# A change to a kernel

A Trainium2 kernel in Tile. Each change is traced through the code before it is run; then its result is given, and at the end why.

## The inputs

From the reference program:

~~~python
kernel_name = 'mk_conv_preact_d4_conv_nchw32_7c7f18'
~~~

The reference program's inputs, by name, type and shape:

~~~text
x: float32 [16, 32, 128, 128]
L0_conv_W2: float32 [128, 32]
L0_conv_b2: float32 [128]
L0_conv_W1: float32 [128, 32, 2]
L0_conv_b1: float32 [128]
L1_conv_weight: float32 [32, 32, 3, 3]
L2_conv_weights1: float32 [32, 32, 32, 32]
L3_conv_conv1_w: float32 [32, 160, 3, 3]
L3_conv_conv1_b: float32 [32]
L3_conv_conv2_w: float32 [32, 32, 3, 3]
L3_conv_conv2_b: float32 [32]
L3_conv_conv3_w: float32 [32, 32, 3, 3]
L3_conv_conv3_b: float32 [32]
L3_conv_conv4_w: float32 [32, 32, 3, 3]
L3_conv_conv4_b: float32 [32]
L3_conv_conv5_w: float32 [32, 32, 3, 3]
L3_conv_conv5_b: float32 [32]
L3_conv_conv6_w: float32 [32, 32, 3, 3]
L3_conv_conv6_b: float32 [32]
L3_conv_conv7_w: float32 [32, 32, 3, 3]
L3_conv_conv7_b: float32 [32]
L3_conv_deconv1_w: float32 [32, 32, 2, 2]
L3_conv_deconv1_b: float32 [32]
L3_conv_deconv2_w: float32 [32, 32, 2, 2]
L3_conv_deconv2_b: float32 [32]
L3_conv_deconv3_w: float32 [32, 32, 2, 2]
L3_conv_deconv3_b: float32 [32]
~~~

## The kernel

This version passes the check below. Parts that the changes do not touch are left out, as marked.

~~~python
import copy
from contextlib import ExitStack
import concourse.bass as bass
import concourse.tile as tile
from concourse import bass_isa, mybir
F32 = mybir.dt.float32
F16 = mybir.dt.float16
I32 = mybir.dt.int32
AF = mybir.ActivationFunctionType
ALU = mybir.AluOpType
AX = mybir.AxisListType
PSUM = bass.MemoryType.PSUM
B, C, H, W = 16, 32, 128, 128
# ... lines 14 to 17 left out
PW = W + 4
PADDED = PW * PW
# ... lines 20 to 51 left out
    p1 = ps.tile([128, 512], F32, name="acc")
# ... lines 53 to 59 left out
    p2 = ps.tile([128, 512], F32, name="acc")
# ... lines 61 to 65 left out
    both = keep.tile([128, 2, n], F32, name=name)
# ... lines 67 to 69 left out
def stage0(nc, tc, keep, cst, x, xs, w0, b1, b2, x1):
# ... lines 71 to 73 left out
    KIND = {F: 1, I: 2, G: 3, O: 0}
    SWAPPED = (I, G)
    with ExitStack() as ctx:
        sm = ctx.enter_context(tc.tile_pool(name="s0_sm", bufs=1))
        stat0 = sm.tile([128, NG, 32, 6], F32, name="stat0")
        mv = sm.tile([128, NG, 2], F32, name="mv0")
        with tc.tile_pool(name="s0_ld", bufs=4) as ld, tc.tile_pool(name="s0_ps", bufs=2, space=PSUM) as ps:
# ... lines 81 to 90 left out
        wr = sm.tile([128, 12, 32], F32, name="wr")
# ... lines 92 to 97 left out
        bias = sm.tile([128, 4], F32, name="bias2")
# ... lines 99 to 113 left out
        xp = ctx.enter_context(tc.tile_pool(name="s0_x", bufs=2))
        rp = ctx.enter_context(tc.tile_pool(name="s0_r", bufs=3))
        gp = ctx.enter_context(tc.tile_pool(name="s0_g", bufs=2))
        def flat(t, g):
            return t[:, g].rearrange("p t h -> p (t h)")
        def load(ch):
            steps = slice(T * ch * H, T * (ch + 1) * H)
            xn = xp.tile([128, NG, T, H], F32, name="xn")
# ... lines 122 to 153 left out
        xn, res = load(0)
# ... lines 155 to 157 left out
        with tc.tile_pool(name="s0_gps", bufs=1, space=PSUM) as gps:
# ... lines 159 to 194 left out
            waiting, before = [], None
            for ch in range(NT):
                n = rows(ch)
                following = load(ch + 1) if ch + 1 < NT else None
                for s in range(2 * T):
# ... lines 200 to 213 left out
                    if s >= T or ch:
                        at = (ch, res, s // 2 - T // 2, 0) if s >= T else (ch - 1, previous, s // 2, 1)
                        add(*at, s % 2)
                        if s % 2:
                            waiting.append(at)
# ... lines 219 to 224 left out
                    elif waiting:
# ... lines 226 to 241 left out
            for at in waiting:
# ... lines 243 to 250 left out
        with tc.tile_pool(name="s0_ps2", bufs=2, space=PSUM) as ps:
# ... lines 252 to 256 left out
    p = ps.tile([128, 512], F32, name="acc")
# ... lines 258 to 261 left out
def by_rows(nc, tile, dram, store=False):
    for j in range(4):
        part = tile[32 * j : 32 * j + 32]
        rows = bass.AP(dram.tensor, dram.offset + j * dram.ap[0][0], [list(v) for v in dram.ap[1:]])
        if store:
            nc.sync.dma_start(rows, part)
        else:
            nc.sync.dma_start(part, rows)
def jc_rows(t, b, half, at=0, rows=16):
    first = t.offset + b * CHW + (64 * half + at) * W
    return bass.AP(t.tensor, first, [[16 * W, 4], [HW, C], [1, rows * W]])
class Weave:
    def __init__(self, work):
# ... lines 275 to 277 left out
        self.draining = self.alone = False
        self.stretch = 1.0
        self.finished, self.count, self.put_off, self.for_act, self.ends = -1, 0, [], [], {}
    def later(self, us, step):
        self.count += 1
        v = self.base + us * self.stretch, self.count, step
        self.put_off.append(v)
        return v
# ... lines 286 to 299 left out
    def done(self, v):
        if v in self.put_off or v in self.for_act:
            self.run(v)
# ... lines 303 to 310 left out
    def step(self):
        v = self.pending or next(self.work, None)
        self.pending, wait, us = None, 0.0, 0.0
# ... lines 314 to 317 left out
        elif isinstance(v, tuple) and v[0] == "done":
# ... lines 319 to 321 left out
            wait = 2.0 * late if self.draining else end - self.now + 0.3
# ... lines 323 to 354 left out
        us = w.step()
# ... lines 356 to 362 left out
    last = {}
    for i in nc.cur_bb.bb.instructions[start:]:
        if i.engine in last:
# ... lines 366 to 371 left out
        last[i.engine] = i
# ... lines 373 to 375 left out
SUMMED = ("summed",)
def rest(nc, tc, cst, sel16, bias, m1, r1, a, d, out):
    with ExitStack() as ctx:
        sm = ctx.enter_context(tc.tile_pool(name="s1_sm", bufs=1))
        stat = sm.tile([128, B, 8, 6], F32, name="stat2")
        with tc.tile_pool(name="s1_ps0", bufs=2, space=PSUM) as ps:
            first = Differences(nc, sm, ps, cst, sel16, m1, r1, a["adder_w"], d, stat)
        bg = ctx.enter_context(tc.tile_pool(name="b_ps", bufs=4, space=PSUM))
        after = After(nc, tc, "left", sm, bg, cst, bias, a, d, stat, out)
        weave = after.weave = Weave(after.work(range(NG - 1)))
        start = len(nc.cur_bb.bb.instructions)
        with ExitStack() as front:
            first.run(tc, front, weave)
        keep_order(nc, tc, start)
# ... lines 390 to 396 stand in the diff
        drain(weave, end.weave)
class Differences:
    R = 64
    P = W + 2
    def __init__(self, nc, sm, ps, cst, sel16, m1, r1, w, d, stat):
        self.nc, self.sel16, self.d, self.stat = nc, sel16, d, stat
        P = self.P
# ... lines 404 to 409 left out
        top = sm.tile([128, 1], F32, name="top")
        nc.vector.tensor_reduce(top, qw, AX.X, ALU.max, apply_absolute_value=True)
# ... lines 412 to 423 left out
        taps = sm.tile([128, 8], F32, name="taps")
# ... lines 425 to 428 left out
        p = ps.tile([128, 512], F32, name="acc")
# ... lines 430 to 441 left out
        self.ring = [sm.tile([128, 8, P], F16, name=f"qt{i}") for i in range(2)]
# ... lines 443 to 445 left out
        for row in (0, H + 1):
# ... lines 447 to 455 left out
        self.nc.scalar.activation(t, t, AF.Identity, bias=self.shift[:, b : b + 1], scale=self.r128[:, b : b + 1])
# ... lines 457 to 462 left out
        flat = qt.rearrange("p r w -> p (r w)")
        nc.vector.tensor_scalar(flat, flat, -127.0, 127.0, ALU.max, ALU.min)
        first = q_d.offset + (b * C * (H + 2) + 64 * (i // 2) + 8 * (i % 2) + 1) * P
        to = bass.AP(q_d.tensor, first, [[16 * P, 4], [(H + 2) * P, C], [1, 8 * P]])
# ... lines 467 to 471 left out
        first = q_d.offset + (b * C * (H + 2) + self.R * half) * P
        whole = bass.AP(q_d.tensor, first, [[0, 4], [(H + 2) * P, C], [1, (self.R + 2) * P]])
# ... lines 474 to 494 left out
        self.weave.pe, self.weave.dve = start + 2.6, start + 5.6
# ... lines 496 to 509 left out
        kh, kw = tap // 3, tap % 3
# ... lines 511 to 521 left out
        self.weave.pe = max(self.weave.pe, self.weave.now) + 0.45
# ... lines 523 to 530 left out
    def run(self, tc, ctx, weave):
        nc, R, P = self.nc, self.R, self.P
        self.weave = weave
        self.xp = ctx.enter_context(tc.tile_pool(name="s1_x", bufs=2, side="right"))
# ... lines 535 to 537 left out
        ps = ctx.enter_context(tc.tile_pool(name="s1_ps", bufs=4, space=PSUM))
        with tc.tile_pool(name="s1_x0", bufs=4, side="right") as pool:
# ... lines 540 to 546 left out
        def sums(unit, until, last=False):
# ... lines 548 to 555 left out
        before = None
# ... lines 557 to 565 left out
                        unit["acc"] = [ps.tile([128, 512], F32, name="acc1") for _ in range(4)]
# ... lines 567 to 624 left out
    p = ps.tile([128, 512], F32, name="acc")
# ... lines 626 to 633 left out
    p = ps.tile([128, 512], F32, name="acc")
# ... lines 635 to 639 left out
def inv_sqrt_into(nc, pool, weave, out, v, n, eps):
# ... lines 641 to 646 left out
    for k in range(4):
        nc.vector.tensor_mul(t, y, y)
        nc.vector.tensor_mul(t, t, a)
        nc.vector.tensor_scalar(t, t, -0.5, 1.5, ALU.mult, ALU.add)
        nc.vector.tensor_mul(out if k == 3 else y, y, t)
# ... lines 652 to 658 stand in the diff
    def __init__(self, nc, sm, wts, deconv, conv, bd, bias, store):
        self.nc, self.bd, self.b3, self.store = nc, bd, bias, store
        self.names = deconv, conv
        self.wts = wts
        self.bias = sm.tile([128, 1], F32, name=f"b_{conv}")
    def compose(self, pool, ps):
        nc, (deconv, conv) = self.nc, self.names
        wt = replicated(nc, pool, self.wts[deconv], 4, "co_d")
        w3 = replicated(nc, pool, self.wts[conv], 9, "co_c")
        p = ps.tile([128, 512], F32, name="acc")
        yield -20.0
        for par in range(4):
# ... lines 671 to 699 left out
        p = ps.tile([128, 512], F32, name="acc")
        for j in range(4):
            nc.tensor.matmul(p[32 * j : 32 * j + 32, :1], t[:32, 24], self.bd[:32], start=True, stop=True)
        yield SUMMED
        nc.vector.tensor_add(self.bias, p[:, :1], self.b3)
    def loaded(self, pool):
        u = copy.copy(self)
# ... lines 707 to 753 stand in the diff
    PARTS[_n] = ((_t,), (0, 1, 2), _r, 0, 2, 5, -1.0)
    for _m, _u, _c in (("l", 0, 1), ("r", 2, 2)):
# ... lines 756 to 762 left out
class After:
    def __init__(self, nc, tc, side, sm, ps, cst, bias, a, d, stat, out):
        self.nc, self.tc, self.side, self.ps, self.cst, self.bias = nc, tc, side, ps, cst, bias
        self.a, self.d, self.stat, self.out = a, d, stat, out
        self.spare, self.banks = None, 0
        self.buffers = {"t_x": 4, "xm": 3, "xw": 2, "t_w": 3, "t_r": 4, "frames": 2, "gm": 3, "e_v": 3, "l_x": 2}
        store = [d["up"][i] for i in range(3)]
        self.up5 = Composed(nc, sm, a, "deconv1", "conv5", bias[:, 7:8], bias[:, 4:5], store[0])
        self.up6 = Composed(nc, sm, a, "deconv2", "conv6", bias[:, 8:9], bias[:, 5:6], store[1])
        self.up7 = Composed(nc, sm, a, "deconv3", "conv7", bias[:, 9:10], bias[:, 6:7], store[2])
    def pool(self, name, bufs=1):
        return self.tc.tile_pool(name=name, bufs=bufs, side=self.side)
# ... lines 775 to 787 left out
    def acc(self):
        self.banks += 1
        ps = self.spare if self.weave.alone and self.banks // 4 % 2 else self.ps
        return ps.tile([128, 512], F32, name="acc")
# ... lines 792 to 825 left out
    def forward(self, g):
        nc, tc, cst, d, weave = self.nc, self.tc, self.cst, self.d, self.weave
        x2, xm_d, z_d = d["x2"], d["xm"], d["z"]
        ahead = self.buffers["t_x"]
        with self.pool("t_m") as mp:
# ... lines 831 to 837 left out
            with self.pool("t_t") as tp, ExitStack() as rows:
# ... lines 839 to 875 left out
                        xm = tp.tile([128, 4, M1], F32, name="xm", bufs=self.buffers["xm"])
# ... lines 877 to 908 left out
                for n in range(10):
# ... lines 910 to 916 left out
                    if n >= 2:
                        yield -0.5
                        weave.done(ready[n - 2, 1])
                        if n >= 3:
                            weave.done(outs[n - 3])
                        yield second(n - 2)
# ... lines 923 to 929 stand in the diff
                yield from self.mixing(g, xs, wp, wt)
    def modes(self, g, b, pool, xs, steps):
        nc, weave, xm_d = self.nc, self.weave, self.d["xm"]
        xw = pool.tile([128, 16, 32], F32, name="xw", bufs=self.buffers["xw"])
        first = xm_d.offset + (4 * g + b) * 32768
        for half in range(2):
# ... lines 936 to 940 left out
        def add():
            for half in range(2):
# ... lines 943 to 945 left out
                for dst, neg in (
                    (x[:, 1:, 1:], xw[part, :0:-1, :0:-1]),
                    (x[:, 1:, 0], xw[part, :0:-1, 0]),
                    (x[:, 0, 1:], xw[part, 0, :0:-1]),
                    (x[:, 0, 0:1], xw[part, 0, 0:1]),
                ):
# ... lines 952 to 958 stand in the diff
        return w
    def mixing(self, g, xs, wp, wt):
        nc, weave, z_d = self.nc, self.weave, self.d["z"]
        zp = [self.acc() for _ in range(2)]
        zv = [z.rearrange("p (y k b) -> p y k b", k=4, b=8) for z in zp]
        for ky in range(M1):
# ... lines 965 to 973 left out
                )
            if ky % 4 == 3 and len(wt) < M1 // 4:
# ... lines 976 to 982 stand in the diff
            for y in range(2):
                dst = zs[:, half, :, :, 16 * y : 16 * y + 16].rearrange("p b k y -> p y k b")
                nc.vector.tensor_copy(dst, zv[y][:, :, :, 4 * half : 4 * half + 4])
        weave.dve += 2.0
        yield -2.5
        for half in range(2):
            for j in range(4):
# ... lines 990 to 996 stand in the diff
        ahead = self.buffers["t_r"]
        with self.pool("t_z") as zp_, self.pool("t_r", ahead) as rp:
            def rows(n):
                first = g * 4 * CHW + (4 * (n // 2) + 64 * (n % 2)) * W
                return lambda t: bass.AP(t.tensor, t.offset + first, [[HW, 128], [32 * W, 2], [1, 4 * W]])
# ... lines 1002 to 1055 left out
            for n in range(16):
                s, half = n // 2, n % 2
                pf = [self.acc() for _ in range(2)]
                for i in range(4):
                    for r in range(2):
# ... lines 1061 to 1065 left out
                            start=True,
                            stop=True,
# ... lines 1068 to 1074 stand in the diff
            take_out(*previous)
            weave.later(7.0, lambda: [load(ch, half) for ch in range(self.buffers["frames"]) for half in range(2)])
            mv = zp_.tile([128, 1, 2], F32, name="mv3")
            nc.vector.bn_aggr(mv[:, 0, :], stat.rearrange("p a b -> p (a b)"))
            yield from normalised(nc, zp_, self.ps, weave, mv, 1, cst["avg2_bc"], 1e-5, self.stats3)
            nc.vector.scalar_tensor_tensor(
                self.shift3, self.stats3[:, 0], -1.0, self.stats3[:, 1], ALU.mult, ALU.mult
            )
# ... lines 1083 to 1093 stand in the diff
            return chunk(ch), lo, hi, chunk(ch)[:, off : off + hi - lo, 2 : W + 2]
        def load(ch, half):
            t, lo, hi, v = parts(ch, half)
            nc.sync.dma_start(v, bc_view(x3, g).rearrange("p (h w) -> p h w", w=W)[:, lo:hi, :])
        def normalise(ch, half, us):
            t, lo, hi, v = parts(ch, half)
            def step():
# ... lines 1101 to 1105 left out
                own = slice(10 * half, 10 * half + 10)
                nc.scalar.copy(t[:, own, 1], t[:, own, 3])
                nc.scalar.copy(t[:, own, W + 2], t[:, own, W])
                weave.act += 2.0
            return weave.later(us, step)
        def padded(ch, top, bottom):
            return self.d["xn"][g].rearrange("p (h w) -> p h w", w=PW)[:, 16 * ch + top : 16 * ch + bottom, :]
# ... lines 1113 to 1125 stand in the diff
        gm = [pool.tile([128, GRAM], F32, name="gm", bufs=tables_ahead) for _ in range(tables_ahead)]
        for k in range(tables_ahead):
# ... lines 1128 to 1134 stand in the diff
            for j in range(0, W, width):
                for blk in range(4):
                    part = slice(32 * blk, 32 * blk + 32)
                    nc.tensor.matmul(
                        gram[blk][j : j + width, at : at + n],
# ... lines 1140 to 1145 left out
        for ch in range(H // 16):
# ... lines 1147 to 1149 left out
            for l in range(2, 18):
# ... lines 1151 to 1170 left out
                if (ch, half) in ((0, 0), (H // 16 - 1, 1)):
# ... lines 1172 to 1174 left out
                    for k, cols in enumerate(ends):
                        nc.vector.tensor_copy(c[:, :, 2 * k : 2 * k + 2], xp[:, rows, cols])
                weave.dve += 0.3
                def following(ch=ch, half=half):
# ... lines 1179 to 1190 stand in the diff
        t = pool.tile([128, 5, 24], F32, name="es_t")
        nc.vector.tensor_tensor(t, bcast(f[:, :], 1, 5), cst["edge_mean"].rearrange("p (k f) -> p k f", k=5), ALU.mult)
        nc.vector.tensor_reduce(red[:, 4, :], t, AX.X, ALU.add)
        for k in range(5):
            for blk in range(4):
                w = pool.tile([128, GRAM], F32, name="es_w", bufs=1)
                nc.vector.tensor_tensor_reduce(
                    w, gram[blk][:, :GRAM], gm[k], 1.0, 0.0, ALU.mult, ALU.add, accum_out=red[:, blk, k : k + 1]
# ... lines 1199 to 1205 stand in the diff
        yield -2.0
        p = self.acc()
# ... lines 1208 to 1211 left out
        own = pool.tile([128, 4, 5], F32, name="es_own")
# ... lines 1213 to 1223 left out
        nc, tc, cst, weave, bias = self.nc, self.tc, self.cst, self.weave, self.bias
        y2 = self.padded(kept.enter_context(self.pool("e_y2")), 32, "y2")
# ... lines 1226 to 1233 left out
    def first_layers(self, g, fp, frames, y2):
        nc, tc, weave = self.nc, self.tc, self.weave
        sides = fp.tile([128, H + 4, 4], F32, name="sides")
        ops = fp.tile([128, 2, 5], F32, name="ops")
        wf = fp.tile([128, 90, 32], F32, name="wf")
        b1 = fp.tile([128, 4], F32, name="b1")
        with self.pool("e_v", self.buffers["e_v"]) as pool:
# ... lines 1241 to 1250 left out
            for n in range(10):
                k, half = n // 2, n % 2
                for part, i in (((0, 81 - 45), 0), ((81 - 45, 45), 1)) if half else (((0, 45), 0),):
                    s = ops[:, i, k : k + 1]
                    to, t = wf[:, 45 * half + part[0] : 45 * half + part[1]], v[n][:, part[0] : part[1]]
                    if k == 0:
                        nc.vector.tensor_scalar(to, t, s, None, ALU.mult)
                    else:
                        nc.vector.scalar_tensor_tensor(to, t, s, to, ALU.mult, ALU.add)
# ... lines 1260 to 1268 stand in the diff
                yield from self.small_layers(cp, None, y1, y2)
    def small_layers(self, cp, rp, y1, y2):
        nc, tc, weave, bias = self.nc, self.tc, self.weave, self.bias
        wc = self.wc
        if not y1:
# ... lines 1274 to 1351 stand in the diff
        nc.vector.memset(t[:, n + 1, :], 0.0)
        nc.vector.memset(t[:, :, 0], 0.0)
        nc.vector.memset(t[:, :, n + 1], 0.0)
        self.weave.dve += 0.5
        return t
    def pooled(self, pool, a, rows, n):
        t = pool.tile([128, 128], F32, name="pooled", bufs=4)
        v = t[:, : rows * n // 4]
        src = a.rearrange("p (r a w b) -> p r w a b", a=2, b=2, w=n // 2)
# ... lines 1361 to 1384 stand in the diff
            nc.tensor.matmul(p[32 * j : 32 * j + 32, :4], tap_of("all", 25), cst["m4_bc"], start=True, stop=True)
        yield SUMMED
        nc.vector.tensor_scalar(b1, p[:, :4], self.bias[:, 0:1], None, ALU.add)
        cps = [self.acc() for _ in range(4)]
        for s, n in enumerate("lr"):
            for tap in range(11):
                for j in range(4):
                    for blk in range(4):
                        rows = slice(32 * blk, 32 * blk + 32)
# ... lines 1394 to 1401 stand in the diff
                            src,
                            start=tap == 0 and s == 0,
                            stop=tap == 10,
                            skip_group_check=True,
# ... lines 1406 to 1420 stand in the diff
                    for blk in range(4):
                        rows = slice(32 * blk, 32 * blk + 32)
# ... lines 1423 to 1429 stand in the diff
                if edge and tap == 23:
                    n, j, first, row = edge
                    for part, col, wide in ((n, 0, 5), (n + "l", 1, 2), (n + "r", W + 1, 2)):
                        width = W if wide == 5 else 1
                        o = first + (W - 1 if part == n + "r" else 0)
                        for cut_tap in range(2 * wide + 1):
                            for blk in range(4):
# ... lines 1437 to 1439 left out
                                nc.tensor.matmul(
# ... lines 1441 to 1445 left out
                                    skip_group_check=True,
                                )
# ... lines 1448 to 1472 stand in the diff
        for v in spreads:
            weave.done(v)
    def last(self, g):
        nc, tc, cst, weave = self.nc, self.tc, self.cst, self.weave
        with self.pool("l_y") as yp, self.pool("l_x", self.buffers["l_x"]) as xp:
            ahead = self.buffers["l_x"]
            y6 = self.y6
# ... lines 1480 to 1505 left out
            def done(x, unit):
                for blk in range(4):
                    v = inner(x)[:, blk]
                    nc.scalar.activation(v, v, AF.Identity, bias=mean[:, blk : blk + 1])
                weave.act += 4.4
                following[unit] = weave.later(4.0 if weave.alone else 14.0, lambda: store(x, unit))
# ... lines 1512 to 1521 left out
            def complete(unit):
                while following.get(unit):
                    weave.done(following[unit])
            for unit in range(4):
                complete(unit - ahead)
                x = xr[unit]
# ... lines 1528 to 1534 stand in the diff
                        nc.vector.scalar_tensor_tensor(
                            v,
# ... lines 1537 to 1570 left out
    both = np.einsum("apr,bpq->abrq", s, s)
# ... lines 1572 to 1580 left out
        for r, r2, width, at in [(64, 64 + a, 64, 68 * a) for a in range(3)] + [(*v, 32, n) for v, n in GRAM_AT.items()]:
# ... lines 1582 to 1591 left out
    parts = {
        "m4_bc": (p[:, None] // 32 == np.arange(4)).astype(np.float32),
        "m2_b2": (p[:, None] // 32 % 2 == np.arange(2)).astype(np.float32),
        "avg2_bc": 0.5 * same(p // 2),
        "avg32_bc": same(p // 32) / np.float32(32),
        "avg8_jc": same(p % 32 // 2) / np.float32(8),
# ... lines 1598 to 1606 left out
    at, n = {}, 0
    for name, a in parts.items():
        at[name] = (n, n + a.shape[1])
# ... lines 1610 to 1630 left out
    both = np.stack([modes, modes[:, :, neg][:, :, :, neg]]).reshape(2, C, C, 2, 16, 8, 4)
# ... lines 1632 to 1639 left out
    a["bias"] = np.stack([np.tile(v[f"L3_conv_{n}_b"], 4) for n in convs + deconvs], 1)
# ... lines 1641 to 1643 left out
def program(nc, tc, a, at, out):
    def scratch(name, *shape):
        return nc.dram_tensor(name, shape, F32, kind="Internal").ap()
# ... lines 1647 to 1652 left out
    with tc.tile_pool(name="keep", bufs=1) as keep:
        cw = keep.tile(list(a["consts"].shape), F32, name="cw")
        nc.scalar.dma_start(cw, a["consts"])
        cst = {n: cw[:, lo:hi] for n, (lo, hi) in at.items()}
        sel16 = keep.tile([128, 9, 32], F16, name="sel16")
        nc.scalar.dma_start(sel16, a["sel16"])
        bias = keep.tile([128, 10], F32, name="bias")
        nc.scalar.dma_start(bias, a["bias"])
        m1, r1 = stage0(nc, tc, keep, cst, a["x"], a["xs"], a["w0"], a["b1"], a["b2"], d["x1"])
        rest(nc, tc, cst, sel16, bias, m1, r1, a, d, out)
def kernel(**inputs):
# ... lines 1664 to 1670 stand in the diff
        a[n[3:-5]] = nc.dram_tensor(n, t.shape, mybir.dt.from_np(t.dtype), kind="ExternalInput").ap()
    out = nc.dram_tensor("out_0_dram", (B, C, H, W), F32, kind="ExternalOutput").ap()
    with tile.TileContext(nc) as tc:
        program(nc, tc, a, at, out)
    r = run_bass_kernel_spmd(nc, [arrays], core_ids=[0])
    return r.results[0]["out_0_dram"].swapaxes(2, 3)
~~~

## The check

Each version is built for the chip and then run in the instruction-level simulator with its race detector on. The run must end, and the outputs must be finite and agree with the reference within bounds. A version can fail by a data race, a semaphore race, a deadlock, NaN or inf, wrong values, a read of memory that it has not written, or a refusal by the build. The simulator fills memory that was never written with NaN and refuses most reads of bytes that still belong to an earlier tile. Tile gives a tile its slot at its first write; tiles of one tag take their slots in the order in which the code first writes them, while other ready work may be reordered; a deadlock over slots is found when the kernel is built. The race detector takes semaphore waits and drains, with what follows from them, as order. Queue order serves between TensorE's matmuls and transposes, except in the row-tile case below; on another engine it does not order a compute instruction's write after an earlier compute instruction's read, whatever the distance. It also counts as data races, when nothing orders them, two engines on one PSUM bank and 32-partition quadrant, reads included; two matmuls from different row tiles of one tiling mode into one bank and quadrant; and two Pool instructions in which different Q7 cores both read or both write the same 16 partitions, the cores being counted from each operand's start partition. A wait on an engine's compute instruction covers its earlier compute instructions. Most reads of SBUF or PSUM bytes last written under another tensor's name are refused, padding included.

## Change 1, to the kernel above

~~~diff
--- before.py
+++ after.py
@@ -390,7 +390,7 @@
         end = copy.copy(after)
         end.side, end.ps = "right", ctx.enter_context(tc.tile_pool(name="c_ps", bufs=4, space=PSUM))
         end.spare = bg
-        end.buffers = {"t_x": 8, "xm": 8, "xw": 4, "t_w": 6, "t_r": 8, "frames": 4, "gm": 5, "e_v": 6, "l_x": 4}
+        end.buffers = {"t_x": 8, "xm": 8, "xw": 4, "t_w": 6, "t_r": 8, "frames": 3, "gm": 5, "e_v": 6, "l_x": 4}
         end.weave = Weave(end.work([NG - 1]))
         end.weave.now = end.weave.base = weave.now
         end.weave.finished = B - 1
@@ -652,7 +652,8 @@
     weave.dve += 2.0
 def replicated(nc, pool, src, n, name):
     wr = pool.tile([128, n, 32], F32, name=name)
-    nc.sync.dma_start(wr, bass.AP(src.tensor, src.offset, [[0, 4], [n * 32, 32], [1, n * 32]]))
+    whole = bass.AP(src.tensor, src.offset, [[0, 4], [n * 32, 32], [1, n * 32]])
+    by_rows(nc, wr.rearrange("p t o -> p (t o)"), whole)
     return wr
 MEET = {(0, 0): ((0, 1),), (0, 1): ((1, 0), (2, 1)), (1, 0): ((0, 0), (1, 1)), (1, 1): ((2, 0),)}
 class Composed:
@@ -707,47 +708,49 @@
         u.t = pool.tile([128, 25, 32], F32, name=f"u_{self.names[1]}")
         self.nc.sync.dma_start(u.t.rearrange("p t o -> p (t o)"), self.store)
         return u
-    def round(self, src, n, acc, pick):
+    def round(self, n, rows, acc, pick):
         nc, t = self.nc, self.t
         for tap in range(4):
             for j in range(4):
-                par, row, rows, o = pick(j)
-                top, left = row + par // 2 + tap // 2, par % 2 + tap % 2
                 for blk in range(4):
                     part = slice(32 * blk, 32 * blk + 32)
+                    par, o, src, _, _ = pick(part, blk, j)
+                    top, left = par // 2 + tap // 2, par % 2 + tap % 2
                     nc.tensor.matmul(
                         acc[blk][32 * j : 32 * j + 32, o : o + rows * n],
                         t[part, 4 * par + tap, :],
-                        src[part, top : top + rows, left : left + n],
+                        src[:, top : top + rows, left : left + n],
                         start=tap == 0,
                         stop=tap == 3,
                         skip_group_check=True,
                     )
-            yield rows * n / 512 * 0.2 + 0.95
+            yield rows * n / 512 * 0.2 + 0.95 if rows * n > 64 else 0.3
             if tap != 2:
                 continue
+            edges = []
             for j in range(4):
-                par, row, rows, o = pick(j)
-                pr, pc = par // 2, par % 2
-                col = o + pc * (n - 1)
-                parts = [(2 + pc, slice(col, (rows - 1) * n + col + 1, n), rows)]
-                if row == 0 and pr == 0:
-                    parts += [(0, slice(o, o + n), n), (4 + pc, slice(col, col + 1), 1)]
-                if row + rows == n and pr == 1:
-                    at = (rows - 1) * n
-                    parts += [(1, slice(o + at, o + at + n), n), (6 + pc, slice(at + col, at + col + 1), 1)]
-                for k, to, width in parts:
-                    for blk in range(4):
-                        part = slice(32 * blk, 32 * blk + 32)
-                        b = self.bd[part]
-                        nc.tensor.matmul(
-                            acc[blk][32 * j : 32 * j + 32, to],
-                            t[part, 16 + k, :],
-                            bass.AP(b.tensor, b.offset, [list(b.ap[0]), [0, width]]),
-                            start=False,
-                            stop=False,
-                            skip_group_check=True,
-                        )
+                for blk in range(4):
+                    par, o, _, first, last = pick(slice(32 * blk, 32 * blk + 32), blk, j)
+                    pr, pc = par // 2, par % 2
+                    col = o + pc * (n - 1)
+                    parts = [(2 + pc, slice(col, (rows - 1) * n + col + 1, n), rows)]
+                    if first and pr == 0:
+                        parts += [(0, slice(o, o + n), n), (4 + pc, slice(col, col + 1), 1)]
+                    if last and pr == 1:
+                        at = (rows - 1) * n
+                        parts += [(1, slice(o + at, o + at + n), n), (6 + pc, slice(at + col, at + col + 1), 1)]
+                    edges += [(i, j, blk, *v) for i, v in enumerate(parts)]
+            for _, j, blk, k, to, width in sorted(edges, key=lambda v: v[:3]):
+                part = slice(32 * blk, 32 * blk + 32)
+                b = self.bd[part]
+                nc.tensor.matmul(
+                    acc[blk][32 * j : 32 * j + 32, to],
+                    t[part, 16 + k, :],
+                    bass.AP(b.tensor, b.offset, [list(b.ap[0]), [0, width]]),
+                    start=False,
+                    stop=False,
+                    skip_group_check=True,
+                )
             yield 0.4
 PARTS = {"all": ((0, 1, 2), (0, 1, 2), 0, 0, 5, 5, 1.0)}
 for _n, _t, _r in (("t", 0, 1), ("b", 2, 2)):
@@ -923,7 +926,7 @@
                 rows.close()
                 wp = rows.enter_context(self.pool("t_w", self.buffers["t_w"]))
                 wt = [self.weights(wp, i) for i in range(self.buffers["t_w"])]
-                yield -36.0
+                yield -21.0
                 for n in range(8):
                     while steps[n]:
                         weave.done(steps[n])
@@ -952,7 +955,7 @@
                     nc.vector.scalar_tensor_tensor(dst, neg, sign, dst, ALU.mult, ALU.add)
             weave.dve += 2.4
             steps[2 * b + 1] = None
-        steps[2 * b + 1] = weave.later(24.0, add)
+        steps[2 * b + 1] = weave.later(14.0, add)
     def weights(self, pool, i):
         w = pool.tile([128, 4, 16, C], F32, name="mix")
         self.nc.sync.dma_start(w, self.a["mix"][i])
@@ -976,7 +979,7 @@
                 wt.append(self.weights(wp, len(wt)))
             yield 1.0
             if ky % 4 == 3 and 8 < ky < M1 - 1 and not weave.draining:
-                yield -5.0
+                yield -2.5
         yield SUMMED
         zs = wp.tile([128, 2, 4, 4, 32], F32, name="zs", bufs=1)
         for half in range(2):
@@ -990,7 +993,7 @@
                 first = z_d.offset + 4 * g * 32768 + 512 * half + 128 * j
                 dst = bass.AP(z_d.tensor, first, [[1024, 32], [32768, 4], [1, 128]])
                 nc.sync.dma_start(dst, zs[32 * j : 32 * j + 32, half].rearrange("p b k y -> p b (k y)"))
-        yield -4.0
+        yield -1.5
     def back(self, g, load):
         nc, tc, cst, d, weave = self.nc, self.tc, self.cst, self.d, self.weave
         x2, x3, z_d = d["x2"], d["x3"], d["z"]
@@ -1068,7 +1071,7 @@
                         )
                 yield 0.8
                 if previous:
-                    yield -4.5
+                    yield -3.2
                     take_out(*previous)
                 previous = n, pf
             yield SUMMED
@@ -1083,11 +1086,12 @@
             yield -2.5
     def frames(self, g, pool):
         nc, x3, weave = self.nc, self.d["x3"], self.weave
-        ring = [pool.tile([128, 20, W + 4], F32, name=f"xp{i}") for i in range(self.buffers["frames"])]
+        ring = [pool.tile([128, 32, W + 4], F32, name=f"xp{i}") for i in range(self.buffers["frames"])]
         for t in ring:
             nc.vector.memset(t[:, :, 0], 0.0)
             nc.vector.memset(t[:, :, W + 3], 0.0)
         chunk = lambda ch: ring[ch % len(ring)]
+        window = lambda ch: ring[(ch + 8) % len(ring)]
         def parts(ch, half):
             lo, hi = max(16 * ch - 2 + 10 * half, 0), min(16 * ch + 8 + 10 * half, H)
             off = lo - (16 * ch - 2)
@@ -1113,13 +1117,16 @@
         def store(ch, half):
             top, bottom = (0 if ch == 0 else 2, 10)[half], (10, 20 if ch == H // 16 - 1 else 18)[half]
             nc.sync.dma_start(padded(ch, top, bottom), chunk(ch)[:, top:bottom, :])
-        def again(ch, half):
-            own = slice(10 * half, 10 * half + 10)
-            nc.sync.dma_start(chunk(ch)[:, own, :], padded(ch, own.start, own.stop))
-        return load, normalise, store, again, chunk
+        def again(ch):
+            t = self.d["xn"]
+            rows = bass.AP(
+                t.tensor, t.offset + g * 128 * PADDED + 4 * ch * PW, [[PADDED, 128], [32 * PW, 4], [1, 8 * PW]]
+            )
+            nc.sync.dma_start(window(ch).rearrange("p (q r) w -> p q (r w)", q=4), rows)
+        return load, normalise, store, again, chunk, window
     def statistics(self, g, pool, frames, sides, out, tables):
         nc, cst, weave = self.nc, self.cst, self.weave
-        load, normalise, store, again, chunk = frames
+        load, normalise, store, again, chunk, _ = frames
         ahead = self.buffers["frames"]
         ready = {(n // 2, n % 2): normalise(n // 2, n % 2, 0.5 + 4.0 * n) for n in range(2 * ahead)}
         tables_ahead = self.buffers["gm"]
@@ -1128,7 +1135,7 @@
             nc.gpsimd.dma_start(gm[k], self.a["gram"][:, k])
         f = pool.tile([128, 24], F32, name="es_f")
         ends = (slice(2, 4), slice(W, W + 2))
-        yield -14.0
+        yield -9.0
         gram = [self.acc() for _ in range(4)]
         def products(xp, l, rows, width, at, start, stop):
             n = (width + 4) * (rows.stop - rows.start)
@@ -1179,12 +1186,13 @@
                     if ch + ahead < H // 16:
                         load(ch + ahead, half)
                         ready[ch + ahead, half] = normalise(ch + ahead, half, 18.0)
-                    else:
-                        again(ch + ahead - H // 16, half)
+                    elif half and ch >= 6:
+                        for n in range(ch - 6, ahead if ch == 7 else 1):
+                            again(n)
                 ready[ch + ahead, half] = weave.later(2.0, following)
             yield -1.0
         tables()
-        yield -3.0
+        yield -1.0
         for k, s in enumerate((1, 0, 3, 2)):
             nc.vector.tensor_reduce(f[:, 4 + k : 5 + k], sides[:, 2 : H + 2, s], AX.X, ALU.add)
         red = pool.tile([128, 5, 5], F32, name="es_red")
@@ -1199,7 +1207,7 @@
                 )
                 weave.dve += 0.7
                 if blk % 2:
-                    yield -1.0
+                    yield -0.4
             if len(gm) < 5:
                 gm.append(pool.tile([128, GRAM], F32, name="gm", bufs=tables_ahead))
                 nc.gpsimd.dma_start(gm[-1], self.a["gram"][:, len(gm) - 1])
@@ -1260,9 +1268,9 @@
                     weave.dve += 0.1 + 0.033 * (part[1] - part[0])
                 if len(v) < 10:
                     table()
-                yield -2.0
+                yield -1.2
         with self.pool("e_y1") as y1p:
-            y1 = self.padded(y1p, 64, "y1")
+            y1 = self.quartered(y1p, 64, "y1")
             self.wc = {"conv2": replicated(nc, y1p, self.a["conv2"], 9, "w_conv2")}
             yield from self.conv1(g, y1p, frames, y1, sides, wf, b1)
             with self.pool("e_c2") as cp:
@@ -1274,78 +1282,102 @@
             for n in ("conv3", "conv4"):
                 wc[n] = replicated(nc, cp, self.a[n], 9, f"w_{n}")
             up5, up6 = self.up5.loaded(cp), self.up6.loaded(cp)
-            y3, y4, y5 = (self.padded(cp, n, f"y{i}") for n, i in ((16, 3), (16, 4), (32, 5)))
+            y3, y5 = self.quartered(cp, 16, "y3"), self.quartered(cp, 32, "y5")
+            y4 = self.padded(cp, 16, "y4")
             self.y6 = y6 = self.padded(rp, 64, "y6")
-            yield -12.0
-        def conv(src, n, name, evict):
-            rows = min(n // 4, 512 // n)
-            for r in range(0, n, 4 * rows):
-                acc = [self.acc() for _ in range(4)]
-                if r:
-                    weave.done(self.rest_of_y1)
-                for tap in range(9):
-                    kh, kw = tap // 3, tap % 3
-                    for j in range(4):
-                        for blk in range(4):
-                            part = slice(32 * blk, 32 * blk + 32)
-                            at = r + rows * j + kh
-                            nc.tensor.matmul(
-                                acc[blk][32 * j : 32 * j + 32, : rows * n],
-                                wc[name][part, tap, :],
-                                src[part, at : at + rows, kw : kw + n],
-                                start=tap == 0,
-                                stop=tap == 8,
-                            )
-                    yield rows * n / 512 * 1.0 + 0.15
-                yield SUMMED
-                for blk in range(4):
-                    evict(r, rows, acc[blk][:, : rows * n], blk)
-                yield -2.0
-        def pool_into(dst, n, b):
-            def evict(r, rows, acc, blk):
-                top, half = 1 + r // 2, rows // 2
-                self.spread(
-                    lambda part, j: dst[part, top + half * j : top + half * j + half, 1 : 1 + n // 2],
-                    self.pooled(cp, acc, rows, n),
+            yield -7.0
+        def conv(name, n, rows, pick, evict, taps=range(9), before=None):
+            acc = [self.acc() for _ in range(4)]
+            for i, tap in enumerate(taps):
+                if i == 6 and before:
+                    weave.done(before)
+                for j in range(4):
+                    for blk in range(4):
+                        part = slice(32 * blk, 32 * blk + 32)
+                        nc.tensor.matmul(
+                            acc[blk][32 * j : 32 * j + 32, : rows * n],
+                            wc[name][part, tap, :],
+                            pick(part, blk, j)[:, tap // 3 : tap // 3 + rows, tap % 3 : tap % 3 + n],
+                            start=i == 0,
+                            stop=i == 8,
+                        )
+                yield rows * n / 512 * 1.0 + 0.15
+            yield SUMMED
+            for blk in range(4):
+                evict(blk, acc[blk][:, : rows * n])
+            yield -2.0
+        def parities(acc, rows, n):
+            return acc.rearrange("p (c r w) -> p c r w", c=2, w=n)
+        def between(y, top, rows, n, pr):
+            v = y[:, top + pr : top + pr + 2 * rows - 1 : 2, 1 : 2 * n + 1]
+            return v.rearrange("p r (w c) -> p c r w", c=2)
+        if y1:
+            order = [3, 4, 5, 6, 7, 8, 0, 1, 2]
+            for half in range(2):
+                yield from conv(
+                    "conv2",
+                    64,
+                    8,
+                    lambda part, blk, j: y1[part, j, 8 * half :],
+                    lambda blk, acc: self.evict(
+                        y2[:, 1 + 8 * blk + 4 * half : 5 + 8 * blk + 4 * half, 1:33],
+                        self.pooled(cp, acc, 8, 64),
+                        bias[:, 1:2],
+                        blk,
+                    ),
+                    order,
+                    None if half else self.rest_of_y1,
+                )
+            return
+        yield from conv(
+            "conv3",
+            32,
+            8,
+            lambda part, blk, j: y2[part, 8 * j :],
+            lambda blk, acc: self.evict(y3[:, blk, 1:5, 1:17], self.pooled(cp, acc, 8, 32), bias[:, 2:3], blk),
+        )
+        self.neighbours(y3, 4)
+        yield from conv(
+            "conv4",
+            16,
+            4,
+            lambda part, blk, j: y3[part, j],
+            lambda blk, acc: self.evict(
+                y4[:, 1 + 4 * blk : 5 + 4 * blk, 1:17], acc.rearrange("p (r w) -> p r w", w=16), bias[:, 3:4], blk
+            ),
+        )
+        acc = [self.acc() for _ in range(4)]
+        for par in range(4):
+            yield from up5.round(
+                16, 4, acc, lambda part, blk, j: (par, 64 * par, y4[part, 4 * j :], j == 0, j == 3)
+            )
+        yield SUMMED
+        for blk in range(4):
+            for pr in range(2):
+                self.evict(
+                    between(y5[:, blk], 1, 4, 16, pr),
+                    parities(acc[blk][:, 128 * pr : 128 * pr + 128], 4, 16),
+                    up5.bias,
                     blk,
-                    bias[:, b : b + 1],
-                    nc.vector,
                 )
-            return evict
-        def flat(r, rows, acc, blk):
-            self.spread(
-                lambda part, j: y4[part, 1 + r + rows * j : 1 + r + rows * j + rows, 1:17],
-                acc.rearrange("p (r w) -> p r w", w=16),
-                blk,
-                bias[:, 3:4],
-                nc.vector,
-            )
-        def upsampled(src, n, up, dst):
-            rows = min(n, 512 // n)
-            for r in range(0, n, rows):
-                acc = [self.acc() for _ in range(4)]
-                yield from up.round(src, n, acc, lambda j: (j, r, rows, 0))
-                yield SUMMED
-                for blk in range(4):
-                    self.spread(
-                        lambda part, j: dst[
-                            part,
-                            1 + 2 * r + j // 2 : 2 * (r + rows) + j // 2 : 2,
-                            1 + j % 2 : 2 * n + j % 2 : 2,
-                        ],
-                        acc[blk][:, : rows * n].rearrange("p (r w) -> p r w", w=n),
-                        blk,
-                        up.bias,
-                        nc.vector if n == 16 or blk % 2 else nc.scalar,
-                    )
-                yield -2.0 if n == 16 else -8.0
-        if y1:
-            yield from conv(y1, 64, "conv2", pool_into(y2, 64, 1))
-            return
-        yield from conv(y2, 32, "conv3", pool_into(y3, 32, 2))
-        yield from conv(y3, 16, "conv4", flat)
-        yield from upsampled(y4, 16, up5, y5)
-        yield from upsampled(y5, 32, up6, y6)
+        self.neighbours(y5, 8)
+        yield -2.0
+        for pr in range(2):
+            acc = [self.acc() for _ in range(4)]
+            for pc in range(2):
+                yield from up6.round(
+                    32, 8, acc, lambda part, blk, j: (2 * pr + pc, 256 * pc, y5[part, j], blk == 0, blk == 3)
+                )
+            yield SUMMED
+            for blk in range(4):
+                self.evict(
+                    between(y6, 1 + 16 * blk, 8, 32, pr),
+                    parities(acc[blk], 8, 32),
+                    up6.bias,
+                    blk,
+                    nc.vector if blk % 2 else nc.scalar,
+                )
+            yield -2.5
     def padded(self, pool, n, name):
         nc, t = self.nc, pool.tile([128, n + 2, n + 2], F32, name=name)
         nc.vector.memset(t[:, 0, :], 0.0)
@@ -1361,24 +1393,39 @@
         self.nc.vector.tensor_reduce(v, src, AX.XY, ALU.max)
         self.weave.dve += 0.65
         return v.rearrange("p (r w) -> p r w", w=n // 2)
-    def spread(self, dst, src, blk, b, engine):
+    def evict(self, dst, src, b, blk, engine=None):
         nc, weave = self.nc, self.weave
-        for j in range(4):
-            d, s = dst(slice(32 * blk, 32 * blk + 32), j), src[32 * j : 32 * j + 32]
-            bj = b[32 * j : 32 * j + 32]
-            if blk % 2 == 0 if weave.alone else engine is nc.vector:
-                nc.vector.tensor_scalar(d, s, bj, None, ALU.add)
-                weave.dve += 0.3
-            else:
-                nc.scalar.activation(d, s, AF.Identity, bias=bj)
-                weave.act += 0.45
+        us = src.free_size() / 960 + 0.1
+        if blk % 2 == 0 if weave.alone else engine is not nc.scalar:
+            nc.vector.tensor_scalar(dst, src, b, None, ALU.add)
+            weave.dve += us
+        else:
+            nc.scalar.activation(dst, src, AF.Identity, bias=b)
+            weave.act += us + 0.15
+    def quartered(self, pool, n, name):
+        nc, t = self.nc, pool.tile([128, 4, n // 4 + 2, n + 2], F32, name=name)
+        nc.vector.memset(t[:32, :, 0, :], 0.0)
+        nc.vector.memset(t[96:, :, n // 4 + 1, :], 0.0)
+        nc.vector.memset(t[:, :, :, 0], 0.0)
+        nc.vector.memset(t[:, :, :, n + 1], 0.0)
+        self.weave.dve += 0.6
+        return t
+    def neighbours(self, t, n, above=True, below=True):
+        w = t.shape[3]
+        for q in range(3):
+            a, b = t[32 * q : 32 * q + 32], t[32 * q + 32 : 32 * q + 64]
+            if above:
+                self.nc.vector.tensor_copy(b[:, :, 0, 1 : w - 1], a[:, :, n, 1 : w - 1])
+            if below:
+                self.nc.vector.tensor_copy(a[:, :, n + 1, 1 : w - 1], b[:, :, 1, 1 : w - 1])
+        self.weave.dve += 3 * (above + below) * (4 * (w - 2) / 960 + 0.1)
     def conv1(self, g, pool, frames, y1, sides, wf, b1):
-        nc, tc, cst, weave, R = self.nc, self.tc, self.cst, self.weave, 16
+        nc, tc, cst, weave = self.nc, self.tc, self.cst, self.weave
         def tap_of(n, i):
             at, const = PART_AT[n]
             size = PARTS[n][4] * PARTS[n][5]
             return wf[:, const if i == size else at + i, :]
-        _, _, _, again, chunk = frames
+        _, _, _, again, _, window = frames
         ahead = self.buffers["frames"]
         p = self.acc()
         for j in range(4):
@@ -1394,8 +1441,8 @@
                         if tap == 10:
                             src = cst["ones"][rows, :32]
                         else:
-                            v = sides[rows, tap // 2 + 4 * j, 2 * s + tap % 2 : 2 * s + tap % 2 + 1]
-                            src = bass.AP(v.tensor, v.offset, [list(v.ap[0]), [4 * R, 8], [4, 4]])
+                            at = tap // 2 + 32 * j
+                            src = sides[rows, at : at + 32, 2 * s + tap % 2]
                         nc.tensor.matmul(
                             cps[blk][32 * j : 32 * j + 32, 32 * s : 32 * s + 32],
                             tap_of(n, tap)[rows],
@@ -1406,15 +1453,15 @@
                         )
                 yield 0.6
         yield SUMMED
-        cut = pool.tile([128, 4, 2, 8, 4], F32, name="cut")
+        cut = pool.tile([128, 4, 2, 32], F32, name="cut")
         for blk in range(4):
-            nc.vector.tensor_copy(cut[:, blk].rearrange("p s h r -> p (s h r)"), cps[blk][:, :64])
+            nc.vector.tensor_copy(cut[:, blk].rearrange("p s r -> p (s r)"), cps[blk][:, :64])
         weave.dve += 0.8
         spreads = []
-        for ch in range(H // R):
-            xp = chunk(ch)
+        for ch in range(8):
+            xp = window(ch)
             acc = [self.acc() for _ in range(4)]
-            edge = {0: ("t", 0, 0, 1), H // R - 1: ("b", 3, 3 * W, 17)}.get(ch)
+            edge = {0: ("t", 0, 0, 1), 7: ("b", 3, 3 * W, 29)}.get(ch)
             for tap in range(25):
                 kh, kw = tap // 5, tap % 5
                 for j in range(4):
@@ -1423,7 +1470,7 @@
                         nc.tensor.matmul(
                             acc[blk][32 * j : 32 * j + 32, :],
                             tap_of("all", tap)[rows],
-                            xp[rows, 4 * j + kh : 4 * j + kh + 4, kw : kw + W],
+                            xp[rows, 8 * j + kh : 8 * j + kh + 4, kw : kw + W],
                             start=tap == 0,
                             stop=tap == 24,
                         )
@@ -1448,25 +1495,22 @@
                             yield 0.3
                 yield 1.15
             yield SUMMED
-            if ch + ahead < H // R:
-                for half in range(2):
-                    again(ch + ahead, half)
+            if ch + ahead < 8:
+                again(ch + ahead)
             out = []
             for blk in range(4):
-                a4 = acc[blk].rearrange("p (r w) -> p r w", w=W)
-                for s, col in enumerate((0, W - 1)):
-                    nc.vector.tensor_tensor(a4[:, :, col], a4[:, :, col], cut[:, blk, s, ch, :], ALU.add)
-                weave.dve += 0.3
+                sides_of = acc[blk].rearrange("p (r w) -> p r w", w=W)[:, :, :: W - 1]
+                both = cut[:, blk, :, 4 * ch : 4 * ch + 4].rearrange("p s r -> p r s")
+                nc.vector.tensor_tensor(sides_of, sides_of, both, ALU.add)
+                weave.dve += 0.17
                 out.append(self.pooled(pool, acc[blk], 4, W))
-            def spread(top=1 + R // 2 * ch, out=out):
+            def spread(ch=ch, out=out):
                 for blk in range(4):
-                    self.spread(
-                        lambda part, j: y1[part, top + 2 * j : top + 2 * j + 2, 1:65],
-                        out[blk],
-                        blk,
-                        b1[:, blk : blk + 1],
-                        nc.scalar,
+                    self.evict(
+                        y1[:, blk, 1 + 2 * ch : 3 + 2 * ch, 1:65], out[blk], b1[:, blk : blk + 1], blk, nc.scalar
                     )
+                if ch in (0, 7):
+                    self.neighbours(y1, 16, ch == 7, ch == 0)
             spreads.append(weave.later(5.0, spread))
             yield -2.0
         self.rest_of_y1 = spreads.pop()
@@ -1528,7 +1572,18 @@
                 for pr in range(2):
                     acc = [self.acc() for _ in range(4)]
                     for pc in range(2):
-                        yield from up.round(y6, 64, acc, lambda j: (2 * pr + pc, 16 * unit + 4 * j, 4, 256 * pc))
+                        yield from up.round(
+                            64,
+                            4,
+                            acc,
+                            lambda part, blk, j: (
+                                2 * pr + pc,
+                                256 * pc,
+                                y6[part, 16 * unit + 4 * j :],
+                                (unit, j) == (0, 0),
+                                (unit, j) == (3, 3),
+                            ),
+                        )
                     yield SUMMED
                     for blk in range(4):
                         v = inner(x)[:, blk, pr::2].rearrange("p r (w b) -> p r w b", b=2)
@@ -1664,7 +1719,7 @@
     import concourse.bacc as bacc
     from concourse.bass_utils import run_bass_kernel_spmd
     arrays, at = layout(inputs)
-    nc = bacc.Bacc("TRN2", target_bir_lowering=False, num_devices=1)
+    nc = bacc.Bacc("TRN2", target_bir_lowering=False, num_devices=1, dynamic_dma_scratch_size=4096)
     arrays = {f"in_{n}_dram": t for n, t in arrays.items()}
     a = {}
     for n, t in arrays.items():
~~~

### Trace

1. Hunks in order.
- `end.buffers`: "frames" 4 to 3.
- `replicated`: one DMA with a zero-step leading dim becomes four through `by_rows`.
- `Composed.round`: `pick(part, blk, j)` gives parity, column offset, source view, first and last; edge matmuls are sorted.
- `yield` and `later` constants in forward, modes, mixing, back, statistics and first_layers.
- `frames`: ring tiles 20 to 32 rows, new `window`, new `again(ch)`, six values returned.
- `statistics`: refill only at `ch >= 6`.
- `first_layers` and `small_layers`: y1, y3, y5 quartered; conv2 tap order; up5 and up6 unrolled.
- `spread` replaced by `evict`; `quartered` and `neighbours` added.
- `conv1`: windows, `sides`, `cut`, edge row 29, y1 eviction.
- `last`: new pick.
- `Bacc`: `dynamic_dma_scratch_size=4096`.

2. `replicated`. `whole` has ap `[[0,4],[n*32,32],[1,n*32]]`. `by_rows` takes offset + j*0 and dims `[[n*32,32],[1,n*32]]` into `tile[32j:32j+32]` of shape [32, n*32]. All 128 partitions are written with the same bytes as before.

3. Ring in statistics, ahead 3. `chunk(ch)` is ring[ch%3]: chunks 5, 6, 7 sit in 2, 0, 1. `window(0)`=ring[8%3=2], `window(1)`=ring[0], `window(2)`=ring[1]. Following (5,·) does nothing. Following (6,1) runs `range(0, 1)`, so again(0) overwrites chunk 5. Following (7,1) runs `range(1, 3)`, so again(1) and again(2) overwrite chunks 6 and 7. Ahead 2: chunks 6, 7 in 0, 1; `window(0)`=ring[0] at (6,1), `window(1)`=ring[1] at (7,1), from `range(1, 2)`. Each overwrite comes after both halves of its chunk were issued to the products, so Tile orders the refill behind those reads.

4. Does again(0) read DRAM rows not yet stored? It reads padded rows 32q..32q+7, at most 103. Chunk 5 stores up to 80+18=98 and chunk 6 half 0 stores 98 to 106. The call belongs to (6,1), after (6,0). The `store` call lines are left out, but again(1) (up to 107) and again(2) (up to 111) wait for ch 7, and by then chunk 6 reaches 114. Window 7 ends at 96+28+8=132; `store` of chunk 7 has bottom 20, so 112+20=132. All rows are covered.

5. Are the deferred again calls issued before conv1? Following is `later(2.0, ...)`. After it come `yield -1.0`, `-1.0`, ten of `-0.4`, `-2.0`, and ten of `-1.2` before `window` is read. That is far more than 2, so the calls precede the matmuls. The left-out Weave lines carry the mechanism unchanged.

6. Shape of again: destination [128,4,8*132], source `[[PADDED,128],[32*PW,4],[1,8*PW]]`, equal counts, partition in dim 0. All 32 rows, pad columns included, are written before conv1 reads. Statistics uses rows 0..19 only, with columns 0 and W+3 set by memset over all rows.

7. conv1. Output quarter j, window ch covers rows 32j+4ch..+3 and needs padded rows 32j+4ch..+7, held at 8j..8j+7; `8 * j + kh + 4` reaches 32. Edge "t": local row 1 is padded row 1. Edge "b": local 29 = 24+5, so padded 96+28+5=129; the old value was 112+17=129. They agree. Refill again(ch+ahead) targets ring[(ch+ahead+8)%len], the tile of ch, after its matmuls.

8. `sides[rows, at : at+32, ...]`: at up to 4+96=100, end 132 = H+4. `cps` columns 32s+r match `cut` [4,2,32], and `4*ch : 4*ch+4` picks rows of this window. `[:, :, :: W - 1]` takes columns 0 and 127, shape [128,4,2]; `both` is [128,4,2]. One PSUM and one SBUF input are legal for VectorE; the Trainium skill's PSUM page allows one tensor input from PSUM.

9. y1 is [128,4,18,66], with partitions = quarter, dim 1 = image. Writer: `y1[:, blk, 1+2ch : 3+2ch, 1:65]`, ch 0..7 fills 1..16. Halo: ch 7 runs `above` (row 0 from row 16), ch 0 runs `below` (row 17 from row 1). Outer halos are memset on `[:32]` and `[96:]`, columns 0 and 65 everywhere. Every halo byte is written.

10. conv2 reads `y1[part, j, 8*half:]`: part is quarter blk, j is image. Taps 3..8 of half 0 read local rows 1..9, which spreads 0..4 write; `spreads` other than the popped last are done. Taps 0..2 read row 0, from spread 7, and `if i == 6 and before` issues it first. Half 1 reads rows 8..17. start at i 0, stop at i 8. Output acc[blk]=quarter, partitions=image; y2 rows 1+8blk+4half..+3 tile 1..32.

11. Could the late spread 7 deadlock over `pooled`? Its four `pooled` tiles live in conv1's pool, conv2's in `cp`, and conv1 allocates none after them. The acc banks of ch 7 were already read by `pooled`. It closes there.

12. conv3: `y2[part, 8j:]`, slice end 24+10=34. Into `y3[:, blk, 1:5, 1:17]`, then `neighbours(y3, 4)`: row 0 from row 4, row 5 from row 1. conv4 reads `y3[part, j]`, 6 rows, and writes y4 rows 1+4blk..+3, image on partitions.

13. up5: four parities at columns 64*par of one bank. The skill's PSUM page says a `first_mm` clears bits over the bank and quadrant. Does par 1's start damage par 0? Each `round` finishes taps 0..3 before the next, and only bits are cleared; the data stays. Edge matmuls sit at tap 2 of the same parity. Row tile blk writes only bank acc[blk], so row tiles do not share a bank.

14. Edge flags: up5 has quarter on j (`j == 0`, `j == 3`); up6 quarter on blk (`blk == 0`, `blk == 3`); last `(0,0)` and `(3,3)`, rows 60..63 of 64. `sorted` keys on (i, j, blk), so slices are never compared. Corner slices start from `col`, which includes o.

15. `between(y5[:, blk], 1, 4, 16, pr)`: rows 1+pr..8 by 2, four rows; `parities` of 128 columns from 128pr gives pc at 64pc. For up6: top 1+16blk, eight rows, pc at 256pc. Both are (p,c,r,w). y6 rows 1..64 are complete; y5 halo by `neighbours(y5, 8)` precedes up6.

16. `evict` uses one engine per acc[blk], so no two engines share a bank. `neighbours` copies have one SBUF input, so the two-quadrant hang does not arise. The bias columns b1, bias and up.bias are replicated over the four blocks, and b1 varies by image in its column, as `b1[:, blk : blk + 1]` uses it.

17. Space. Ring: right 4*10560=42240 to 3*16896=50688, +8448; left 21120 to 33792, +12672. y1 +1584, y3 +432, y5 +816. The scratch shrinks from 16384 to 4096, returning 12288. Left alone with y1 grows 14256, some 2 KB over what is returned, and right growth may coincide. The total cannot be formed because pool contents are left out. The GpSimd queue carries the `gm` loads, one contiguous row per partition, so few descriptors; the skill's "288" for a 128-partition transfer is small against the carveout.

18. Callers of `spread` or of a five-value `frames` in left-out lines cannot be seen; both printed unpackings have six names.

19. Weighing: indices, halos, PSUM groups and ring reuse all close. The riskiest new access is the row-0 halo of y1 in conv2, closed by `if i == 6 and before`. The remaining risk is SBUF space at build. The forecast is a pass.

Verdict before the run: it passes the check (chance of passing: 77 in 100).

### Result

The version passed the check. It also gave the right result on a Trainium2 chip.

## Why change 1 passed

A near version produced NaN or inf:

~~~text
NonfiniteError: xn_d has 101376 nan elements, 18.75%
~~~

From that version to this one:

~~~diff
--- before.py
+++ after.py
@@ -1092,4 +1092,5 @@
             nc.vector.memset(t[:, :, W + 3], 0.0)
         chunk = lambda ch: ring[ch % len(ring)]
+        window = lambda ch: ring[(ch + 8) % len(ring)]
         def parts(ch, half):
             lo, hi = max(16 * ch - 2 + 10 * half, 0), min(16 * ch + 8 + 10 * half, H)
@@ -1122,9 +1123,9 @@
                 t.tensor, t.offset + g * 128 * PADDED + 4 * ch * PW, [[PADDED, 128], [32 * PW, 4], [1, 8 * PW]]
             )
-            nc.sync.dma_start(chunk(ch).rearrange("p (q r) w -> p q (r w)", q=4), rows)
-        return load, normalise, store, again, chunk
+            nc.sync.dma_start(window(ch).rearrange("p (q r) w -> p q (r w)", q=4), rows)
+        return load, normalise, store, again, chunk, window
     def statistics(self, g, pool, frames, sides, out, tables):
         nc, cst, weave = self.nc, self.cst, self.weave
-        load, normalise, store, again, chunk = frames
+        load, normalise, store, again, chunk, _ = frames
         ahead = self.buffers["frames"]
         ready = {(n // 2, n % 2): normalise(n // 2, n % 2, 0.5 + 4.0 * n) for n in range(2 * ahead)}
@@ -1186,6 +1187,7 @@
                         load(ch + ahead, half)
                         ready[ch + ahead, half] = normalise(ch + ahead, half, 18.0)
-                    elif half:
-                        again(ch + ahead - H // 16)
+                    elif half and ch >= 6:
+                        for n in range(ch - 6, ahead if ch == 7 else 1):
+                            again(n)
                 ready[ch + ahead, half] = weave.later(2.0, following)
             yield -1.0
@@ -1424,5 +1426,5 @@
             size = PARTS[n][4] * PARTS[n][5]
             return wf[:, const if i == size else at + i, :]
-        _, _, _, again, chunk = frames
+        _, _, _, again, _, window = frames
         ahead = self.buffers["frames"]
         p = self.acc()
@@ -1458,5 +1460,5 @@
         spreads = []
         for ch in range(8):
-            xp = chunk(ch)
+            xp = window(ch)
             acc = [self.acc() for _ in range(4)]
             edge = {0: ("t", 0, 0, 1), 7: ("b", 3, 3 * W, 29)}.get(ch)
~~~

The easiest place to break was the time and slot of the first window refill with `"frames": 3`. `again(0)` reads padded rows 32q to 32q+7 for q 0..3, so rows 96..103 at q = 3. Chunk 5 ends its stores at row 80+18 = 98. The near version called `again(ch + ahead - H // 16)` under `elif half:`, so with ahead 3 it read at ch 5, before chunk 6 had written rows 98..103. That is 6 of 32 rows: 6·132·128 = 101376 elements of 128·32·132 = 540672, exactly the 18.75% in the message. With ahead 2 the same line first fires at ch 6, and chunk 6 reaches 114, so the count fits the three-tile group.

`elif half and ch >= 6` holds `again(0)` back to ch 6, and `again(1)`, `again(2)` to ch 7. The rule is in the code: a DRAM row must be stored before it is reloaded.

The near version had a second fault, which its message does not show: with three tiles `chunk(0)` is `ring[0]`, which chunk 6 still needs. `window(0)`, `ring[8 % 3]`, is the tile of finished chunk 5; with 2 or 4 tiles both names agree.

The trace in hindsight. The forecast was right. Steps 3 and 4 decided it: window 0 takes chunk 5's tile at ch 6, and its highest row, 103, lies below the 106 that chunk 6 half 0 reaches. Step 5 rests on the left-out Weave lines for when `following` runs, and step 4 on the left-out `store` calls. Step 17 left SBUF space open; the build's success settles it. Step 19 named the y1 halo as the riskiest access, while the near version failed at the refill already closed in steps 3 and 4. The pass also settles the doubt in step 18 about unseen callers.

To carry over. When a reload regroups rows that were stored in another grouping, compute for each ring size the highest row of the first reload against the rows stored by then, and check that `index % len(ring)` names a tile already finished with when the ring size no longer divides the chunk count.
